# Reordered per-tile side-work schedule: earlier x1 turns, embedding-column matmuls and next-tile turns, with matching waits for the diagonal blocks

A Trainium2 kernel in raw Bass, reviewed for correctness before it was run.

## The reference

~~~python
import numpy as np
import jax
import jax.numpy as jnp
def _softmax(x, axis=-1):
    return jax.nn.softmax(x, axis=axis)
def _gelu(x):
    return jax.nn.gelu(x, approximate=True)
def _silu(x):
    return jax.nn.silu(x)
def _sigmoid(x):
    return jax.nn.sigmoid(x)
def _layernorm(x, axis=-1, eps=1e-05):
    m = jnp.mean(x, axis=axis, keepdims=True)
    v = jnp.var(x, axis=axis, keepdims=True)
    return (x - m) / jnp.sqrt(v + eps)
def _scatter_add(tgt, idx, src, axis=0):
    return tgt.at[idx].add(src)
def _segment_sum(src, seg, n):
    return jax.ops.segment_sum(src, seg, n)
kernel_name = 'mk_dlrm_tower_d1_rec_r8_594f99'
def setup_inputs(seed: int=0):
    np.random.seed(seed)
    _w = jnp.asarray
    def _rec_inputs():
        import jax
        import jax.numpy as jnp
        _tk = jax.random.key(seed)
        dense_ctx = jax.random.normal(jax.random.fold_in(_tk, 190), (1024, 16), jnp.float32)
        ids = jnp.stack([jax.random.randint(jax.random.fold_in(_tk, 200 + f), (1024,), 0, v, jnp.int32) for f, v in enumerate([125000, 125000, 1000, 1250, 125000, 1250, 12500, 1000, 125000, 12500, 125000, 1250, 1250, 125000, 1000, 12500, 1000, 12500, 12500, 1000, 1000, 125000, 12500, 125000, 12500, 125000, 1000, 125000, 1250, 12500, 12500, 1000, 1000, 12500, 1250, 125000, 1250, 12500, 1250])], axis=1)
        tbl_0 = 0.05 * jax.random.normal(jax.random.fold_in(_tk, 500 + 0), (125000, 16), jnp.float32)
        tbl_1 = 0.05 * jax.random.normal(jax.random.fold_in(_tk, 500 + 1), (125000, 16), jnp.float32)
        tbl_2 = 0.05 * jax.random.normal(jax.random.fold_in(_tk, 500 + 2), (1000, 16), jnp.float32)
        tbl_3 = 0.05 * jax.random.normal(jax.random.fold_in(_tk, 500 + 3), (1250, 16), jnp.float32)
        tbl_4 = 0.05 * jax.random.normal(jax.random.fold_in(_tk, 500 + 4), (125000, 16), jnp.float32)
        tbl_5 = 0.05 * jax.random.normal(jax.random.fold_in(_tk, 500 + 5), (1250, 16), jnp.float32)
        tbl_6 = 0.05 * jax.random.normal(jax.random.fold_in(_tk, 500 + 6), (12500, 16), jnp.float32)
        tbl_7 = 0.05 * jax.random.normal(jax.random.fold_in(_tk, 500 + 7), (1000, 16), jnp.float32)
        tbl_8 = 0.05 * jax.random.normal(jax.random.fold_in(_tk, 500 + 8), (125000, 16), jnp.float32)
        tbl_9 = 0.05 * jax.random.normal(jax.random.fold_in(_tk, 500 + 9), (12500, 16), jnp.float32)
        tbl_10 = 0.05 * jax.random.normal(jax.random.fold_in(_tk, 500 + 10), (125000, 16), jnp.float32)
        tbl_11 = 0.05 * jax.random.normal(jax.random.fold_in(_tk, 500 + 11), (1250, 16), jnp.float32)
        tbl_12 = 0.05 * jax.random.normal(jax.random.fold_in(_tk, 500 + 12), (1250, 16), jnp.float32)
        tbl_13 = 0.05 * jax.random.normal(jax.random.fold_in(_tk, 500 + 13), (125000, 16), jnp.float32)
        tbl_14 = 0.05 * jax.random.normal(jax.random.fold_in(_tk, 500 + 14), (1000, 16), jnp.float32)
        tbl_15 = 0.05 * jax.random.normal(jax.random.fold_in(_tk, 500 + 15), (12500, 16), jnp.float32)
        tbl_16 = 0.05 * jax.random.normal(jax.random.fold_in(_tk, 500 + 16), (1000, 16), jnp.float32)
        tbl_17 = 0.05 * jax.random.normal(jax.random.fold_in(_tk, 500 + 17), (12500, 16), jnp.float32)
        tbl_18 = 0.05 * jax.random.normal(jax.random.fold_in(_tk, 500 + 18), (12500, 16), jnp.float32)
        tbl_19 = 0.05 * jax.random.normal(jax.random.fold_in(_tk, 500 + 19), (1000, 16), jnp.float32)
        tbl_20 = 0.05 * jax.random.normal(jax.random.fold_in(_tk, 500 + 20), (1000, 16), jnp.float32)
        tbl_21 = 0.05 * jax.random.normal(jax.random.fold_in(_tk, 500 + 21), (125000, 16), jnp.float32)
        tbl_22 = 0.05 * jax.random.normal(jax.random.fold_in(_tk, 500 + 22), (12500, 16), jnp.float32)
        tbl_23 = 0.05 * jax.random.normal(jax.random.fold_in(_tk, 500 + 23), (125000, 16), jnp.float32)
        tbl_24 = 0.05 * jax.random.normal(jax.random.fold_in(_tk, 500 + 24), (12500, 16), jnp.float32)
        tbl_25 = 0.05 * jax.random.normal(jax.random.fold_in(_tk, 500 + 25), (125000, 16), jnp.float32)
        tbl_26 = 0.05 * jax.random.normal(jax.random.fold_in(_tk, 500 + 26), (1000, 16), jnp.float32)
        tbl_27 = 0.05 * jax.random.normal(jax.random.fold_in(_tk, 500 + 27), (125000, 16), jnp.float32)
        tbl_28 = 0.05 * jax.random.normal(jax.random.fold_in(_tk, 500 + 28), (1250, 16), jnp.float32)
        tbl_29 = 0.05 * jax.random.normal(jax.random.fold_in(_tk, 500 + 29), (12500, 16), jnp.float32)
        tbl_30 = 0.05 * jax.random.normal(jax.random.fold_in(_tk, 500 + 30), (12500, 16), jnp.float32)
        tbl_31 = 0.05 * jax.random.normal(jax.random.fold_in(_tk, 500 + 31), (1000, 16), jnp.float32)
        tbl_32 = 0.05 * jax.random.normal(jax.random.fold_in(_tk, 500 + 32), (1000, 16), jnp.float32)
        tbl_33 = 0.05 * jax.random.normal(jax.random.fold_in(_tk, 500 + 33), (12500, 16), jnp.float32)
        tbl_34 = 0.05 * jax.random.normal(jax.random.fold_in(_tk, 500 + 34), (1250, 16), jnp.float32)
        tbl_35 = 0.05 * jax.random.normal(jax.random.fold_in(_tk, 500 + 35), (125000, 16), jnp.float32)
        tbl_36 = 0.05 * jax.random.normal(jax.random.fold_in(_tk, 500 + 36), (1250, 16), jnp.float32)
        tbl_37 = 0.05 * jax.random.normal(jax.random.fold_in(_tk, 500 + 37), (12500, 16), jnp.float32)
        tbl_38 = 0.05 * jax.random.normal(jax.random.fold_in(_tk, 500 + 38), (1250, 16), jnp.float32)
        _rk = jax.random.fold_in(_tk, 7)
        W_top1 = 0.0606339 * jax.random.normal(jax.random.fold_in(_tk, 801), (272, 512), jnp.float32)
        W_top2 = 0.0441942 * jax.random.normal(jax.random.fold_in(_tk, 802), (512, 256), jnp.float32)
        W_top3 = 0.0625 * jax.random.normal(jax.random.fold_in(_tk, 803), (256, 1), jnp.float32)
        b_top1 = jnp.zeros((512,), jnp.float32)
        b_top2 = jnp.zeros((256,), jnp.float32)
        return (dense_ctx, ids, tbl_0, tbl_1, tbl_2, tbl_3, tbl_4, tbl_5, tbl_6, tbl_7, tbl_8, tbl_9, tbl_10, tbl_11, tbl_12, tbl_13, tbl_14, tbl_15, tbl_16, tbl_17, tbl_18, tbl_19, tbl_20, tbl_21, tbl_22, tbl_23, tbl_24, tbl_25, tbl_26, tbl_27, tbl_28, tbl_29, tbl_30, tbl_31, tbl_32, tbl_33, tbl_34, tbl_35, tbl_36, tbl_37, tbl_38, W_top1, b_top1, W_top2, b_top2, W_top3)
    dense_ctx, ids, tbl_0, tbl_1, tbl_2, tbl_3, tbl_4, tbl_5, tbl_6, tbl_7, tbl_8, tbl_9, tbl_10, tbl_11, tbl_12, tbl_13, tbl_14, tbl_15, tbl_16, tbl_17, tbl_18, tbl_19, tbl_20, tbl_21, tbl_22, tbl_23, tbl_24, tbl_25, tbl_26, tbl_27, tbl_28, tbl_29, tbl_30, tbl_31, tbl_32, tbl_33, tbl_34, tbl_35, tbl_36, tbl_37, tbl_38, W_top1, b_top1, W_top2, b_top2, W_top3 = _rec_inputs()
    def _L0_rec_setup():
        import jax, jax.numpy as jnp
        import numpy as np
        NUM_FIELD = 39
        CIN_SIZE = [128, 128]
        EMBED_DIM = 16
        BATCH = 256
        key = jax.random.key(seed)
        k1, k2, k3 = jax.random.split(key, 3)
        x_emb = jax.random.normal(k1, (BATCH, NUM_FIELD, EMBED_DIM), dtype=jnp.float32)
        W0 = jax.random.normal(k2, (CIN_SIZE[0], NUM_FIELD * NUM_FIELD), dtype=jnp.float32) * 0.02
        W1 = jax.random.normal(k3, (CIN_SIZE[1], CIN_SIZE[0] * NUM_FIELD), dtype=jnp.float32) * 0.02
        return {'x_emb': x_emb, 'W0': W0, 'W1': W1}
    _L0_rec_all = _L0_rec_setup()
    _L0_rec_in = {k: v for k, v in _L0_rec_all.items() if k in ('W0', 'W1')}
    del _L0_rec_all
    return {'dense_ctx': dense_ctx, 'ids': ids, 'tbl_0': tbl_0, 'tbl_1': tbl_1, 'tbl_2': tbl_2, 'tbl_3': tbl_3, 'tbl_4': tbl_4, 'tbl_5': tbl_5, 'tbl_6': tbl_6, 'tbl_7': tbl_7, 'tbl_8': tbl_8, 'tbl_9': tbl_9, 'tbl_10': tbl_10, 'tbl_11': tbl_11, 'tbl_12': tbl_12, 'tbl_13': tbl_13, 'tbl_14': tbl_14, 'tbl_15': tbl_15, 'tbl_16': tbl_16, 'tbl_17': tbl_17, 'tbl_18': tbl_18, 'tbl_19': tbl_19, 'tbl_20': tbl_20, 'tbl_21': tbl_21, 'tbl_22': tbl_22, 'tbl_23': tbl_23, 'tbl_24': tbl_24, 'tbl_25': tbl_25, 'tbl_26': tbl_26, 'tbl_27': tbl_27, 'tbl_28': tbl_28, 'tbl_29': tbl_29, 'tbl_30': tbl_30, 'tbl_31': tbl_31, 'tbl_32': tbl_32, 'tbl_33': tbl_33, 'tbl_34': tbl_34, 'tbl_35': tbl_35, 'tbl_36': tbl_36, 'tbl_37': tbl_37, 'tbl_38': tbl_38, 'W_top1': W_top1, 'b_top1': b_top1, 'W_top2': W_top2, 'b_top2': b_top2, 'W_top3': W_top3, 'L0_rec_W0': _L0_rec_in['W0'], 'L0_rec_W1': _L0_rec_in['W1']}
def reference(dense_ctx, ids, tbl_0, tbl_1, tbl_2, tbl_3, tbl_4, tbl_5, tbl_6, tbl_7, tbl_8, tbl_9, tbl_10, tbl_11, tbl_12, tbl_13, tbl_14, tbl_15, tbl_16, tbl_17, tbl_18, tbl_19, tbl_20, tbl_21, tbl_22, tbl_23, tbl_24, tbl_25, tbl_26, tbl_27, tbl_28, tbl_29, tbl_30, tbl_31, tbl_32, tbl_33, tbl_34, tbl_35, tbl_36, tbl_37, tbl_38, W_top1, b_top1, W_top2, b_top2, W_top3, L0_rec_W0, L0_rec_W1):
    import jax
    import jax.numpy as jnp
    def _L0_rec_ref(x_emb, W0, W1):
        import jax, jax.numpy as jnp
        import numpy as np
        NUM_FIELD = 39
        CIN_SIZE = [128, 128]
        EMBED_DIM = 16
        BATCH = 256
        B, F, D = x_emb.shape
        x = x_emb
        outs = []
        for W in (W0, W1):
            last = x.shape[1]
            inter = (x[:, :, None, :] * x_emb[:, None, :, :]).reshape(B, last * F, D)
            x = jnp.einsum('bid,hi->bhd', inter, W)
            outs.append(x.sum(axis=-1))
        return jnp.concatenate(outs, axis=-1)
    e = jnp.stack([tbl_0[ids[:, 0]], tbl_1[ids[:, 1]], tbl_2[ids[:, 2]], tbl_3[ids[:, 3]], tbl_4[ids[:, 4]], tbl_5[ids[:, 5]], tbl_6[ids[:, 6]], tbl_7[ids[:, 7]], tbl_8[ids[:, 8]], tbl_9[ids[:, 9]], tbl_10[ids[:, 10]], tbl_11[ids[:, 11]], tbl_12[ids[:, 12]], tbl_13[ids[:, 13]], tbl_14[ids[:, 14]], tbl_15[ids[:, 15]], tbl_16[ids[:, 16]], tbl_17[ids[:, 17]], tbl_18[ids[:, 18]], tbl_19[ids[:, 19]], tbl_20[ids[:, 20]], tbl_21[ids[:, 21]], tbl_22[ids[:, 22]], tbl_23[ids[:, 23]], tbl_24[ids[:, 24]], tbl_25[ids[:, 25]], tbl_26[ids[:, 26]], tbl_27[ids[:, 27]], tbl_28[ids[:, 28]], tbl_29[ids[:, 29]], tbl_30[ids[:, 30]], tbl_31[ids[:, 31]], tbl_32[ids[:, 32]], tbl_33[ids[:, 33]], tbl_34[ids[:, 34]], tbl_35[ids[:, 35]], tbl_36[ids[:, 36]], tbl_37[ids[:, 37]], tbl_38[ids[:, 38]]], axis=1)
    z = _L0_rec_ref(e, L0_rec_W0, L0_rec_W1)
    z = z.reshape(z.shape[0], -1)
    h = jnp.concatenate([z, dense_ctx], axis=1)
    h = jnp.maximum(h @ W_top1 + b_top1, 0.0)
    h = jnp.maximum(h @ W_top2 + b_top2, 0.0)
    y = h @ W_top3
    return y
_drawn_inputs = setup_inputs
def setup_inputs(seed=0):
    import zlib
    import numpy as np
    out = dict(_drawn_inputs(seed))
    spreads = {'b_top1': (0.0, 0.1), 'b_top2': (0.0, 0.1)}
    factors = {'tbl_0': 8.0,
     'tbl_1': 8.0,
     'tbl_2': 8.0,
     'tbl_3': 8.0,
     'tbl_4': 8.0,
     'tbl_5': 8.0,
     'tbl_6': 8.0,
     'tbl_7': 8.0,
     'tbl_8': 8.0,
     'tbl_9': 8.0,
     'tbl_10': 8.0,
     'tbl_11': 8.0,
     'tbl_12': 8.0,
     'tbl_13': 8.0,
     'tbl_14': 8.0,
     'tbl_15': 8.0,
     'tbl_16': 8.0,
     'tbl_17': 8.0,
     'tbl_18': 8.0,
     'tbl_19': 8.0,
     'tbl_20': 8.0,
     'tbl_21': 8.0,
     'tbl_22': 8.0,
     'tbl_23': 8.0,
     'tbl_24': 8.0,
     'tbl_25': 8.0,
     'tbl_26': 8.0,
     'tbl_27': 8.0,
     'tbl_28': 8.0,
     'tbl_29': 8.0,
     'tbl_30': 8.0,
     'tbl_31': 8.0,
     'tbl_32': 8.0,
     'tbl_33': 8.0,
     'tbl_34': 8.0,
     'tbl_35': 8.0,
     'tbl_36': 8.0,
     'tbl_37': 8.0,
     'tbl_38': 8.0,
     'L0_rec_W1': 8.0}
    for name, (base, spread) in spreads.items():
        noise = np.random.default_rng([zlib.crc32(name.encode()), seed]).standard_normal(out[name].shape)
        drawn = base * np.exp(spread * noise) if base else spread * noise
        out[name] = jnp.asarray(drawn.astype(out[name].dtype))
    for name, factor in factors.items():
        out[name] = (out[name] * factor).astype(out[name].dtype)
    return out
~~~

## The kernel before

This version passed the check below.

~~~python
from contextlib import ExitStack
import concourse.bass as bass
import numpy as np
from concourse import mybir
F32 = mybir.dt.float32
F32R = mybir.dt.float32r
BF16 = mybir.dt.bfloat16
I32 = mybir.dt.int32
ALU = mybir.AluOpType
ACT = mybir.ActivationFunctionType
B, FIELDS, D, H = 1024, 39, 16, 128
HID1, HID2 = 512, 256
P = 128
BANK = 512
TILES = B // P
COLS = P * D
SHIFTS = 3
CH = SHIFTS * FIELDS
NCH = -(-(FIELDS // 2 + 1) // SHIFTS)
UNITS = 2 * NCH
HALF = COLS // 2
GRP = P // D
QUARTERS = COLS // BANK
GROUPS = BANK // P
FE = FIELDS + 1
A_AT, E_AT = 0, CH
DT = BANK * 2 // P
KT1, MT1 = 3, HID1 // P
MT2 = HID2 // P
NS, NB, NP, NX = 3, 4, 4, 2
HIGH_LEAD = 2
OWN_LAG = 2
def beside_units():
    work = []
    for q in range(QUARTERS):
        work.append((f"x1t{q}", 0, 2 * BANK))
        for g in range(GROUPS):
            work.append((f"g{q * GROUPS + g}", 0, 4 * GRP * FE))
            if g == 0 and q + 1 < QUARTERS:
                work.append(("ecols", q + 1, P))
    work += [(f"turn{n}", 0, DT * P) for n in range(2)] + [(f"a{q}", 0, BANK) for q in range(QUARTERS)]
    work += [("z2", f, 4 * P) for f in range(FIELDS)]
    work += [("h1", m, 4 * KT1 * P) for m in range(MT1)] + [("h2", m, 4 * MT1 * P) for m in range(MT2)]
    work += [("y", 0, 4 * MT2 * P)]
    total, at, units = sum(w for *_, w in work), 0, [[] for _ in range(UNITS)]
    for piece, n, w in work:
        units[(at + w // 2) * UNITS // total].append((piece, n))
        at += w
    return units
BESIDE = beside_units()
LAST_PIECE = {"z2": FIELDS - 1, "h1": MT1 - 1, "h2": MT2 - 1}
PREPARE = ("turn0", "turn1", "a0", "a1", "a2", "a3")
def unit_of(piece, n=0):
    return next(u for u in range(UNITS) if (piece, n) in BESIDE[u])
SPLIT_AT = unit_of("turn0") - 2
def scalar_uses(previous, following):
    pieces = dict.fromkeys(piece for unit in BESIDE for piece, _ in unit if piece != "ecols")
    return [x for x in pieces if (following if x in PREPARE else previous)]
FULL, FINAL = scalar_uses(True, True), scalar_uses(True, False)
assert len(PREPARE) % NS == 0 and len(FULL) % NS == 0 and len(FINAL) % NS == 0
class Step:
    def __init__(self, i, t, kind="full"):
        self.i, self.t = i, t
        self.layer0 = kind != "tail"
        self.previous = kind != "first"
        self.following = kind in ("first", "full")
        self.order = scalar_uses(self.previous, self.following)
        self.before = (len(PREPARE) if kind == "first" else
                       2 * len(PREPARE) + (TILES - 2) * len(FULL) + len(FINAL) if kind == "tail" else
                       i * (2 * len(FULL)) + (2 * len(PREPARE) + (t - 1) * len(FULL)))
    def tile(self, scale, plus):
        return self.i * (2 * scale) + (self.t * scale + plus)
    def count_before(self, use):
        order = FULL if self.layer0 else FINAL
        return self.before + (order.index(use) + 1 - len(order))
    def count(self, use):
        return self.before + (self.order.index(use) + 1)
def slot(s, u, tiles_on=0):
    return ((s.t + tiles_on) * UNITS + u) % NP
class Opening(Step):
    def __init__(self):
        super().__init__(0, -1, "first")
        self.before = 0
def steps(eng, opening, step):
    opening(Opening())
    step(Step(0, 0, "first"))
    with eng.Fori(0, TILES // 2 - 1) as j:
        step(Step(j, 1))
        step(Step(j + 1, 0))
    step(Step(TILES // 2 - 1, 1, "final"))
    step(Step(TILES // 2, 0, "tail"))
def cin_tower(nc, ids, tables, dense_t, w0_ij, w0_ji, w1_t, w_top1, w_top2, w_top3, b_top1, b_top2,
              pick, ident_bf, ident_f, own_rows, out):
    with ExitStack() as ctx:
        def sb(name, shape, dt=F32):
            return ctx.enter_context(nc.sbuf_tensor(name, shape, dt))
        def psum(name, shape):
            return ctx.enter_context(nc.psum_tensor(name, shape, F32))
        def sem(name):
            return ctx.enter_context(nc.semaphore(name))
        pick_sb = sb("pick_sb", [CH, CH + FE], BF16)
        idb = sb("idb", [P, P], BF16)
        idf = sb("idf", [P, P])
        own = sb("own", [P, GRP])
        w0h = sb("w0h", [CH, NCH, H], F32R)
        w0l = sb("w0l", [CH, NCH, H], F32R)
        w1_sb = sb("w1_sb", [H, FIELDS, H])
        wt1 = sb("wt1", [P, KT1, HID1])
        wt2 = sb("wt2", [P, MT1, HID2])
        wt3 = sb("wt3", [P, MT2, P])
        bt1 = sb("bt1", [P, MT1])
        bt2 = sb("bt2", [P, MT2])
        dense_sb = sb("dense_sb", [P, B])
        idx = [sb(f"idx{t}", [P, FIELDS], I32) for t in range(2)]
        emb = [sb(f"emb{t}", [P, FIELDS, D]) for t in range(2)]
        rest = sb("rest", [P, FIELDS, D])
        parts = sb("parts", [P, D, 3, FIELDS], BF16)
        emb_t = [sb(f"emb_t{t}", [CH, P, D], BF16) for t in range(2)]
        opa = [sb(f"opa{t}", [CH, COLS]) for t in range(2)]
        opb = [sb(f"opb{n}", [CH, HALF]) for n in range(NB)]
        prod = [sb(f"prod{n}", [CH, HALF]) for n in range(NP)]
        prod_h = [sb(f"prod_h{n}", [CH, HALF], F32R) for n in range(NP)]
        prod_l = [sb(f"prod_l{n}", [CH, HALF], F32R) for n in range(NP)]
        x1 = sb("x1", [H, COLS])
        x1t = [sb(f"x1t{n}", [P, GROUPS, H]) for n in range(2)]
        ediag = [sb(f"ediag{n}", [P, GROUPS, GRP, FE]) for n in range(2)]
        g_sb = sb("g_sb", [H, FE, P])
        z2 = sb("z2", [H, P])
        h1 = sb("h1", [P, MT1, P])
        h2 = sb("h2", [P, MT2, P])
        y = sb("y", [1, B])
        w0_raw = [prod[n][:, 0:NCH * H].rearrange("p (c h) -> p c h", c=NCH) for n in range(2)]
        w0s = x1[0:CH, 0:NCH * H].rearrange("p (c h) -> p c h", c=NCH)
        x1_ps = psum("x1_ps", [P, COLS])
        s_ps = [psum(f"s_ps{n}", [P, BANK]) for n in range(NS)]
        ecol_ps = psum("ecol_ps", [P, BANK])
        loads = sem("loads")
        pads_ready = sem("pads_ready")
        w0_sum = sem("w0_sum")
        w0_high = sem("w0_high")
        w0_ready = sem("w0_ready")
        idx_ready = [sem(f"idx_ready{t}") for t in range(2)]
        tile_begun = sem("tile_begun")
        gathered = [sem(f"gathered{t}") for t in range(2)]
        part0_ready = sem("part0_ready")
        rest_ready = sem("rest_ready")
        part1_ready = sem("part1_ready")
        part2_ready = sem("part2_ready")
        s_full = sem("s_full")
        s_drained = sem("s_drained")
        a_ready = sem("a_ready")
        b_ready = [sem(f"b_ready{n}") for n in range(NB)]
        multiplied = sem("multiplied")
        high_ready = sem("high_ready")
        low_ready = sem("low_ready")
        unit_done = sem("unit_done")
        x1_ready = sem("x1_ready")
        ecol_full = sem("ecol_full")
        ediag_ready = sem("ediag_ready")
        y_stored = sem("y_stored")
        LOADS = [(pick_sb[:, :], pick.bitcast(BF16)), (idb[:, :], ident_bf.bitcast(BF16)),
                 (w0_raw[0], w0_ij), (w0_raw[1], w0_ji),
                 (idf[:, :], ident_f), (own[:, :], own_rows), (w1_sb[:, :, :], w1_t),
                 (wt2[:, :, :], w_top2.rearrange("(k p) n -> p k n", p=P)),
                 (wt3[:, :, :], w_top3.rearrange("(k p) n -> p k n", p=P)),
                 (bt1[:, :], b_top1), (bt2[:, :], b_top2),
                 (wt1[:, 0:2, :], w_top1[0:2 * P].rearrange("(k p) n -> p k n", p=P)),
                 (wt1[0:D, 2, :], w_top1[2 * P:2 * P + D]), (dense_sb[0:D, :], dense_t)]
        PADDED = 2
        block = ctx.enter_context(nc.Block())
        @block.sync
        def _(sp):
            def opening(_):
                for n, (dst, src) in enumerate(LOADS):
                    if n == len(LOADS) - PADDED:
                        sp.wait_ge(pads_ready, 2)
                    sp.dma_start(dst, src).then_inc(loads, 16)
            def step(s):
                if not s.layer0:
                    return
                for u in range(UNITS):
                    c, half = divmod(u, 2)
                    slot = (s.t * UNITS + u) % NB
                    cols = slice(half * HALF, (half + 1) * HALF)
                    if u == 0:
                        sp.wait_ge(a_ready, s.tile(1, 1))
                    sp.wait_ge(multiplied, s.tile(UNITS, u + 1))
                    for k in range(SHIFTS):
                        shift = SHIFTS * c + k
                        sp.dma_start(opb[slot][k * FIELDS:(k + 1) * FIELDS, :],
                                     opa[s.t][shift:shift + FIELDS, cols]).then_inc(b_ready[slot], 16)
            steps(sp, opening, step)
            tail = Step(TILES // 2, 0, "tail")
            sp.wait_ge(s_drained, tail.count("y") + NS)
            sp.dma_start(out, y[:, :]).then_inc(y_stored, 16)
            sp.wait_ge(y_stored, 16)
        @block.gpsimd
        def _(pool):
            nc.gpsimd.dma_start(idx[0][:, :], ids[0]).then_inc(idx_ready[0], 16)
            with pool.Fori(0, TILES // 2) as j:
                for t in range(2):
                    pool.wait_ge(idx_ready[t], j * 16 + 16)
                    pool.wait_ge(rest_ready, j * 2 + (t + 1))
                    pool.sem_inc(tile_begun, 1)
                    for f in range(FIELDS):
                        nc.gpsimd.indirect_dma_start(emb[t][:, f, :], None, tables[f],
                                                     bass.IndirectOffsetOnAxis(idx[t][:, f:f + 1], 0)
                                                     ).then_inc(gathered[t], 16)
                        if f == FIELDS // 2:
                            pool.wait_ge(rest_ready, j * 2 + (t + 2))
                            pool.sem_inc(tile_begun, 1)
                            nc.gpsimd.dma_start(idx[1 - t][:, :], ids[bass.ds(j * 2 + (t + 1), 1)].rearrange(
                                "a p f -> (a p) f")).then_inc(idx_ready[1 - t], 16)
            pool.wait_ge(idx_ready[0], (TILES // 2 + 1) * 16)
        @block.tensor
        def _(pe):
            def ring(s, use):
                pe.wait_ge(s_drained, s.count(use))
                return s_ps[s.order.index(use) % NS]
            def await_drained(s, use):
                pe.wait_ge(s_drained, s.count(use) + NS)
            def turn(s, half):
                bank = ring(s, f"turn{half}")[:, :].bitcast(BF16)
                if half == 0:
                    for part in (part0_ready, part1_ready, part2_ready):
                        pe.wait_ge(part, s.tile(1, 2))
                for d in range(DT):
                    mm = nc.tensor.transpose(bank[0:CH, d * P:(d + 1) * P],
                                             parts[:, half * DT + d, :, :].rearrange("p a f -> p (a f)"), idb[:, :])
                mm.then_inc(s_full, 1)
            def quarter(t, q):
                return emb_t[t][:, :, :].rearrange("p b d -> p (b d)")[:, q * BANK:(q + 1) * BANK]
            def operand_a(s, q):
                if q == 0:
                    await_drained(s, "turn1")
                nc.tensor.matmul(ring(s, f"a{q}")[0:CH, :], pick_sb[:, A_AT:A_AT + CH], quarter(1 - s.t if s.t >= 0 else 0, q),
                                 start=True, stop=True).then_inc(s_full, 1)
            def unit(s, u):
                c, half = divmod(u, 2)
                pe.wait_ge(low_ready, s.tile(UNITS, u + 1))
                if c == 0:
                    pe.wait_ge(x1_ready, s.tile(NX, half + 1))
                n = slot(s, u)
                passes = ((w0h, prod_h[n]), (w0h, prod_l[n]), (w0l, prod_h[n]))
                for k, (w, x) in enumerate(passes):
                    for q in range(2):
                        mm = nc.tensor.matmul(x1_ps[:, half * HALF + q * BANK:half * HALF + (q + 1) * BANK],
                                              w[:, c, :], x[:, q * BANK:(q + 1) * BANK],
                                              start=(c == 0 and k == 0),
                                              stop=(c == NCH - 1 and k == len(passes) - 1))
                mm.then_inc(unit_done, 1)
            def ecols(s, q):
                t = s.t if q == 0 else 1 - s.t
                pe.wait_ge(ediag_ready, s.tile(QUARTERS, (q or QUARTERS) - QUARTERS + 1))
                for g in range(GROUPS):
                    mm = nc.tensor.matmul(ecol_ps[:, g * FE:(g + 1) * FE], quarter(t, q)[:, g * P:(g + 1) * P],
                                          pick_sb[:, E_AT:E_AT + FE], start=True, stop=True)
                mm.then_inc(ecol_full, 1)
            def x1_turn(s, q):
                pe.wait_ge(x1_ready, s.tile(NX, q // 2 + 1))
                bank = ring(s, f"x1t{q}")
                for g in range(GROUPS):
                    at = (q * GROUPS + g) * P
                    mm = nc.tensor.transpose(bank[:, g * P:(g + 1) * P], x1[:, at:at + P], idf[:, :])
                mm.then_inc(s_full, 1)
            def interact(s, n):
                q, g = divmod(n, GROUPS)
                if g == 0:
                    await_drained(s, f"x1t{q}")
                    pe.wait_ge(ediag_ready, s.tile(QUARTERS, q - QUARTERS + 2))
                nc.tensor.matmul(ring(s, f"g{n}")[:, 0:GRP * FE], x1t[q % 2][:, g, :],
                                 ediag[q % 2][:, g, :, :].rearrange("p b f -> p (b f)"),
                                 start=True, stop=True).then_inc(s_full, 1)
            def layer1(s, f):
                if f == 0:
                    await_drained(s, f"g{QUARTERS * GROUPS - 1}")
                    ring(s, "z2")
                mm = nc.tensor.matmul(s_ps[s.order.index("z2") % NS][:, 0:P], w1_sb[:, f, :], g_sb[:, f, :],
                                      start=(f == 0), stop=(f == FIELDS - 1))
                if f == FIELDS - 1:
                    mm.then_inc(s_full, 1)
            def dense_layer(s, use, needs, w, rows, m, outs):
                if m == 0:
                    await_drained(s, needs)
                    ring(s, use)
                for k, x in enumerate(rows):
                    mm = nc.tensor.matmul(s_ps[s.order.index(use) % NS][:, m * P:(m + 1) * P],
                                          w[:, k, m * P:(m + 1) * P], x,
                                          start=(k == 0), stop=(k == len(rows) - 1))
                if m == outs - 1:
                    mm.then_inc(s_full, 1)
            def beside(s, u):
                for piece, n in BESIDE[u]:
                    if not (s.following if piece in PREPARE else s.previous):
                        continue
                    if piece == "ecols":
                        ecols(s, n)
                    elif piece == "z2":
                        layer1(s, n)
                    elif piece == "h1":
                        dense_layer(s, "h1", "z2", wt1, (g_sb[:, FIELDS, :], z2[:, :],
                                                         dense_sb[:, bass.ds(s.tile(P, -P), P)]), n, MT1)
                    elif piece == "h2":
                        dense_layer(s, "h2", "h1", wt2, [h1[:, k, :] for k in range(MT1)], n, MT2)
                    elif piece == "y":
                        dense_layer(s, "y", "h2", wt3, [h2[:, k, :] for k in range(MT2)], n, 1)
                    elif piece.startswith("x1t"):
                        x1_turn(s, int(piece[3:]))
                    elif piece.startswith("turn"):
                        turn(s, int(piece[4:]))
                    elif piece.startswith("a"):
                        operand_a(s, int(piece[1:]))
                    elif piece.startswith("g"):
                        interact(s, int(piece[1:]))
            def opening(s):
                pe.sem_inc(unit_done, NP)
                pe.wait_ge(loads, 16 * len(LOADS))
                turn(s, 0)
                turn(s, 1)
                for q in range(QUARTERS):
                    operand_a(s, q)
                pe.wait_ge(w0_ready, 1)
            def step(s):
                for u in range(UNITS):
                    if s.layer0:
                        unit(s, u)
                    beside(s, u)
                    if s.layer0 and u == UNITS - 2:
                        ecols(s, 0)
            steps(pe, opening, step)
        @block.scalar
        def _(act):
            def full(s, use):
                act.wait_ge(s_full, s.count(use))
                return s_ps[s.order.index(use) % NS]
            def split(s, n):
                t = 1 - s.t if s.t >= 0 else 0
                if n == 0:
                    whole = s.i + s.t if s.t >= 0 else 0
                    act.wait_ge(gathered[t], whole * (16 * FIELDS) + 16 * FIELDS)
                else:
                    act.wait_ge(rest_ready, s.tile(1, 2 + 2))
                nc.scalar.copy(parts[:, :, n, :], (emb[t] if n == 0 else rest)[:, :, :].rearrange("p f d -> p d f")
                               ).then_inc((part0_ready, part1_ready)[n], 1)
            def turned(s, half):
                t = 1 - s.t if s.t >= 0 else 0
                bank = full(s, f"turn{half}")
                nc.scalar.copy(emb_t[t][:, :, half * DT:(half + 1) * DT].rearrange("p b d -> p d b"),
                               bank[:, :].bitcast(BF16)[0:CH, :].rearrange("p (d b) -> p d b", d=DT)
                               ).then_inc(s_drained, 1)
            def operand_a(s, q):
                t = 1 - s.t if s.t >= 0 else 0
                nc.scalar.copy(opa[t][:, q * BANK:(q + 1) * BANK], full(s, f"a{q}")[0:CH, :]).then_inc(s_drained, 1)
                if q == QUARTERS - 1:
                    act.drain().then_inc(a_ready, 1)
            def high(s, u, tiles_on=0):
                act.wait_ge(multiplied, s.tile(UNITS, tiles_on * UNITS + u + 1 + NB))
                act.wait_ge(unit_done, s.tile(UNITS, tiles_on * UNITS + u + 1))
                n = slot(s, u, tiles_on)
                nc.scalar.copy(prod_h[n][:, :], prod[n][:, :]).then_inc(high_ready, 1)
            def x1_out(s, half):
                act.wait_ge(unit_done, s.tile(UNITS, UNITS - 1 + half + NP))
                cols = slice(half * HALF, (half + 1) * HALF)
                nc.scalar.copy(x1[:, cols], x1_ps[:, cols]).then_inc(x1_ready, 1)
            def g_out(s, n):
                nc.scalar.copy(g_sb[:, :, n * GRP:(n + 1) * GRP].rearrange("p f b -> p b f"),
                               full(s, f"g{n}")[:, 0:GRP * FE].rearrange("p (b f) -> p b f", b=GRP)
                               ).then_inc(s_drained, 1)
            def relu(s, use, dst, bias, outs):
                bank = full(s, use)
                for m in range(outs):
                    a = nc.scalar.activation(dst[:, m, :], bank[:, m * P:(m + 1) * P], ACT.Relu, bias=bias[:, m:m + 1])
                a.then_inc(s_drained, 1)
            def beside(s, u):
                for use in s.order:
                    if unit_of(use, LAST_PIECE.get(use, 0)) != u:
                        continue
                    if use.startswith("x1t"):
                        q = int(use[3:])
                        nc.scalar.copy(x1t[q % 2][:, :, :].rearrange("p g h -> p (g h)"), full(s, use)[:, :]
                                       ).then_inc(s_drained, 1)
                    elif use.startswith("g"):
                        g_out(s, int(use[1:]))
                    elif use.startswith("turn"):
                        turned(s, int(use[4:]))
                    elif use.startswith("a"):
                        operand_a(s, int(use[1:]))
                    elif use == "z2":
                        nc.scalar.copy(z2[:, :], full(s, use)[:, 0:P]).then_inc(s_drained, 1)
                    elif use == "h1":
                        relu(s, use, h1, bt1, MT1)
                    elif use == "h2":
                        relu(s, use, h2, bt2, MT2)
                    elif use == "y":
                        nc.scalar.copy(y[:, bass.ds(s.tile(P, -P), P)], full(s, use)[0:1, 0:P]).then_inc(s_drained, 1)
            def opening(s):
                act.sem_inc(s_drained, NS)
                act.sem_inc(x1_ready, NX)
                split(s, 0)
                split(s, 1)
                act.wait_ge(w0_sum, 1)
                nc.scalar.copy(w0h[:, :, :], w0s).then_inc(w0_high, 1)
                for half in range(2):
                    turned(s, half)
                for q in range(QUARTERS):
                    operand_a(s, q)
                for u in range(HIGH_LEAD):
                    high(s, u, 1)
            def step(s):
                for u in range(UNITS):
                    if s.layer0 and u + HIGH_LEAD < UNITS:
                        high(s, u + HIGH_LEAD)
                    elif s.layer0 and s.following:
                        high(s, u + HIGH_LEAD - UNITS, 1)
                    if s.following and u == SPLIT_AT:
                        split(s, 0)
                    if s.following and u == SPLIT_AT + 1:
                        split(s, 1)
                    beside(s, u)
                    if s.layer0 and u >= UNITS - 2:
                        x1_out(s, u - (UNITS - 2))
            steps(act, opening, step)
        @block.vector
        def _(dve):
            def split(s, n):
                if n == 0:
                    t = 1 - s.t if s.t >= 0 else 0
                    dve.wait_ge(part0_ready, s.tile(1, 2))
                    nc.vector.tensor_tensor(rest[:, :, :], emb[t][:, :, :],
                                            parts[:, :, 0, :].rearrange("p d f -> p f d"),
                                            ALU.subtract).then_inc(rest_ready, 1)
                else:
                    dve.wait_ge(part1_ready, s.tile(1, 2))
                    nc.vector.tensor_tensor(parts[:, :, 2, :], rest[:, :, :].rearrange("p f d -> p d f"),
                                            parts[:, :, 1, :], ALU.subtract).then_inc(part2_ready, 1)
            def multiply(s, u):
                half, n = u % 2, s.t * UNITS + u
                if s.previous or u >= NP:
                    dve.wait_ge(low_ready, s.tile(UNITS, u + 1 - NP))
                dve.wait_ge(b_ready[n % NB], s.i * (2 * UNITS // NB * 16 * SHIFTS) + (n // NB + 1) * 16 * SHIFTS)
                nc.vector.tensor_tensor(prod[n % NP][:, :], opa[s.t][:, half * HALF:(half + 1) * HALF],
                                        opb[n % NB][:, :], ALU.mult).then_inc(multiplied, 1)
            def low(s, u, tiles_on=0):
                at = tiles_on * UNITS + u
                dve.wait_ge(unit_done, s.tile(UNITS, at + 1))
                dve.wait_ge(high_ready, s.tile(UNITS, at + 1))
                n = slot(s, u, tiles_on)
                nc.vector.tensor_tensor(prod_l[n][:, :], prod[n][:, :], prod_h[n][:, :].bitcast(F32),
                                        ALU.subtract).then_inc(low_ready, 1)
            def own_blocks(s, q):
                dve.wait_ge(s_drained, (s.count(f"x1t{q - 1}") if q else
                                        s.count_before(f"g{QUARTERS * GROUPS - 1}")) + NS)
                dve.wait_ge(ecol_full, s.tile(QUARTERS, q - QUARTERS + 1))
                shape = [P, GROUPS, GRP, FIELDS]
                cols = ecol_ps[:, 0:GROUPS * FE].rearrange("p (g f) -> p g f", g=GROUPS)[:, :, 0:FIELDS]
                nc.vector.tensor_tensor(ediag[q % 2][:, :, :, 0:FIELDS], cols.unsqueeze(2).to_broadcast(shape),
                                        own[:, :].unsqueeze(1).unsqueeze(3).to_broadcast(shape),
                                        ALU.mult).then_inc(ediag_ready, 1)
            def opening(s):
                dve.sem_inc(multiplied, NB)
                dve.sem_inc(rest_ready, 2)
                dve.sem_inc(ediag_ready, 1)
                nc.vector.memset(wt1[:, KT1 - 1, :], 0.0).then_inc(pads_ready, 1)
                nc.vector.memset(dense_sb[:, :], 0.0).then_inc(pads_ready, 1)
                dve.wait_ge(loads, 16 * len(LOADS))
                nc.vector.tensor_tensor(w0s, w0_raw[0], w0_raw[1], ALU.add).then_inc(w0_sum, 1)
                for n in range(2):
                    nc.vector.tensor_copy(ediag[n][:, :, :, FIELDS],
                                          own[:, :].unsqueeze(1).to_broadcast([P, GROUPS, GRP]))
                split(s, 0)
                split(s, 1)
                dve.wait_ge(w0_high, 1)
                nc.vector.tensor_tensor(w0l[:, :, :], w0s, w0h[:, :, :].bitcast(F32),
                                        ALU.subtract).then_inc(w0_ready, 1)
            def step(s):
                for u in range(UNITS):
                    if s.layer0:
                        multiply(s, u)
                    if u:
                        if s.layer0:
                            low(s, u - 1)
                    elif s.previous:
                        low(s, UNITS - 1, -1)
                    for q in range(QUARTERS):
                        if s.previous and u == (unit_of("ecols", q) + OWN_LAG if q else 0):
                            own_blocks(s, q)
                    if s.following and u == SPLIT_AT + HIGH_LEAD:
                        split(s, 0)
                    if s.following and u == SPLIT_AT + HIGH_LEAD + 1:
                        split(s, 1)
            steps(dve, opening, step)
def _constants():
    one = 0x3F80
    part_field = np.arange(CH) % FIELDS
    wanted = [np.arange(CH) % FIELDS, np.arange(FE)]
    pick = np.where(part_field[:, None] == np.concatenate(wanted)[None, :], one, 0).astype(np.uint16)
    own_rows = (np.arange(P)[:, None] // D == np.arange(GRP)[None, :]).astype(np.float32)
    return {"pick": pick, "ident_bf": np.where(np.eye(P) == 1, one, 0).astype(np.uint16),
            "ident_f": np.eye(P, dtype=np.float32), "own_rows": own_rows}
def _pair_weights(w0):
    w = w0.reshape(H, FIELDS, FIELDS)
    ij = np.zeros((CH, NCH, H), w0.dtype)
    ji = np.zeros((CH, NCH, H), w0.dtype)
    i = np.arange(FIELDS)
    for t in range(NCH):
        for k in range(SHIFTS):
            s = SHIFTS * t + k
            rows = slice(k * FIELDS, (k + 1) * FIELDS)
            j = (i + s) % FIELDS
            ij[rows, t] = w[:, i, j].T
            if 0 < s < FIELDS // 2:
                ji[rows, t] = w[:, j, i].T
    return ij, ji
def kernel(**inputs):
    import concourse.bacc as bacc
    from concourse.bass_utils import run_bass_kernel_spmd
    a = {k: np.ascontiguousarray(v) for k, v in inputs.items()}
    arrays = {"ids": np.pad(a["ids"], ((0, P), (0, 0))).reshape(TILES + 1, P, FIELDS)}
    arrays |= {f"tbl_{f}": a[f"tbl_{f}"] for f in range(FIELDS)}
    arrays["dense_t"] = np.ascontiguousarray(a["dense_ctx"].T)
    arrays["w0_ij"], arrays["w0_ji"] = _pair_weights(a["L0_rec_W0"])
    arrays["w1_t"] = np.ascontiguousarray(a["L0_rec_W1"].reshape(H, H, FIELDS).transpose(1, 2, 0))
    arrays |= {"w_top1": a["W_top1"], "w_top2": a["W_top2"], "w_top3": np.pad(a["W_top3"], ((0, 0), (0, P - 1))),
               "b_top1": np.ascontiguousarray(a["b_top1"].reshape(MT1, P).T),
               "b_top2": np.ascontiguousarray(a["b_top2"].reshape(MT2, P).T)}
    arrays |= _constants()
    nc = bacc.Bacc("TRN2", target_bir_lowering=False, num_devices=1)
    ap = {k: nc.dram_tensor(k, v.shape, mybir.dt.from_np(v.dtype), kind="ExternalInput").ap()
          for k, v in arrays.items()}
    out = nc.dram_tensor("score", (1, B), F32, kind="ExternalOutput").ap()
    tables = [ap.pop(f"tbl_{f}") for f in range(FIELDS)]
    cin_tower(nc, tables=tables, out=out, **ap)
    r = run_bass_kernel_spmd(nc, [arrays], core_ids=[0])
    return r.results[0]["score"].reshape(B, 1)
~~~

## The change

The change rearranges the work that runs beside the layer-0 units so that TensorE waits less on the other engines. The x1 transpose and the embedding-column matmul for quarter q+1 are issued before quarter q's interactions, and the two next-tile turns are interleaved with the last quarter's interactions. The quarter-0 column matmul for the following step moves from unit 12 to unit 9. The Vector engine's waits before it rewrites `ediag` are adjusted to the new order.

~~~diff
--- before.py
+++ after.py
@@ -30,16 +30,17 @@
 NS, NB, NP, NX = 3, 4, 4, 2
 HIGH_LEAD = 2
 OWN_LAG = 2
 def beside_units():
-    work = []
+    work = [("x1t0", 0, 2 * BANK)]
     for q in range(QUARTERS):
-        work.append((f"x1t{q}", 0, 2 * BANK))
+        if q + 1 < QUARTERS:
+            work += [("ecols", q + 1, P), (f"x1t{q + 1}", 0, 2 * BANK)]
         for g in range(GROUPS):
+            if q == QUARTERS - 1 and g < 2:
+                work.append((f"turn{g}", 0, DT * P))
             work.append((f"g{q * GROUPS + g}", 0, 4 * GRP * FE))
-            if g == 0 and q + 1 < QUARTERS:
-                work.append(("ecols", q + 1, P))
-    work += [(f"turn{n}", 0, DT * P) for n in range(2)] + [(f"a{q}", 0, BANK) for q in range(QUARTERS)]
+    work += [(f"a{q}", 0, BANK) for q in range(QUARTERS)]
     work += [("z2", f, 4 * P) for f in range(FIELDS)]
     work += [("h1", m, 4 * KT1 * P) for m in range(MT1)] + [("h2", m, 4 * MT1 * P) for m in range(MT2)]
     work += [("y", 0, 4 * MT2 * P)]
     total, at, units = sum(w for *_, w in work), 0, [[] for _ in range(UNITS)]
@@ -51,8 +52,9 @@
 LAST_PIECE = {"z2": FIELDS - 1, "h1": MT1 - 1, "h2": MT2 - 1}
 PREPARE = ("turn0", "turn1", "a0", "a1", "a2", "a3")
 def unit_of(piece, n=0):
     return next(u for u in range(UNITS) if (piece, n) in BESIDE[u])
+ECOLS0_AT = UNITS - 5
 SPLIT_AT = unit_of("turn0") - 2
 def scalar_uses(previous, following):
     pieces = dict.fromkeys(piece for unit in BESIDE for piece, _ in unit if piece != "ecols")
     return [x for x in pieces if (following if x in PREPARE else previous)]
@@ -324,9 +326,9 @@
                 for u in range(UNITS):
                     if s.layer0:
                         unit(s, u)
                     beside(s, u)
-                    if s.layer0 and u == UNITS - 2:
+                    if s.layer0 and u == ECOLS0_AT:
                         ecols(s, 0)
             steps(pe, opening, step)
         @block.scalar
         def _(act):
@@ -447,9 +449,9 @@
                 n = slot(s, u, tiles_on)
                 nc.vector.tensor_tensor(prod_l[n][:, :], prod[n][:, :], prod_h[n][:, :].bitcast(F32),
                                         ALU.subtract).then_inc(low_ready, 1)
             def own_blocks(s, q):
-                dve.wait_ge(s_drained, (s.count(f"x1t{q - 1}") if q else
+                dve.wait_ge(s_drained, (s.count(f"x1t{q}") if q >= 2 else
                                         s.count_before(f"g{QUARTERS * GROUPS - 1}")) + NS)
                 dve.wait_ge(ecol_full, s.tile(QUARTERS, q - QUARTERS + 1))
                 shape = [P, GROUPS, GRP, FIELDS]
                 cols = ecol_ps[:, 0:GROUPS * FE].rearrange("p (g f) -> p g f", g=GROUPS)[:, :, 0:FIELDS]
~~~

## The check

The check is the build for the chip, then a run in the instruction-level simulator with its race detector on. The run must end, and the outputs must be finite and agree with the reference within bounds. The ways it can end:

A. it passes
B. a data race: two accesses to the same memory (SBUF, PSUM or DRAM) that nothing orders, a PSUM bank conflict among them
C. a semaphore race: a wait that different increments can meet, or an increment or clear that is not ordered with a wait and can change what the wait sees
D. deadlock or hang: instructions wait on each other for ever, whether the build finds the cycle, the simulator stops, or the run times out
E. NaN or inf turns up in an output or on the way
F. wrong values: finite, but they differ from the reference by more than the check allows
G. a read of memory that was never written or still holds another tile's data, or an access out of bounds
H. the build refuses the kernel: no space, an operand or instruction that the hardware rules do not allow, or a check of the builder such as low-precision accumulation
I. the chip stops the program with an error

## The review, before the run

T = 2i + t is the step number. The work still totals 60288, about 4306 per unit.

**New placement.**
- Unit 0: x1t0, ecols1, x1t1, g0, g1.
- Unit 1: g2, g3, ecols2, x1t2.
- Unit 2: g4–g6.
- Unit 3: g7, ecols3, x1t3, g8, g9.
- Unit 4: g10, g11, turn0, g12.
- Unit 5: turn1, g13, g14.
- Unit 6: g15, a0–a3, first z2 pieces.

From a0 onward nothing moves. `SPLIT_AT` becomes 2, and `own_blocks` 0–3 run at Vector u = 0, 2, 3, 5.

**Ring of three banks.** Orders hold 30, 24 and 6 uses, all multiples of `NS`. TensorE, ScalarE and `s.order` derive from the same `BESIDE`, so `s_full` and `s_drained` stay in step. `before` is 12 at T=1, 192 at the final step and 216 at the tail, matching the uses issued.

**`ediag` reuse (least trusted).**
- q=2 rewrites `ediag[0]`, read by g0–g3. It waits for x1t2 drained, and x1t2 follows g3.
- q=3 rewrites `ediag[1]`, read by g4–g7. It waits for x1t3, which follows g7.
- q=0 and q=1 wait for the previous step's g15. In FULL that is index 21. At T=7 the wait is 192+22−30+3 = 187, and T=6's g15 drain gives 162+22+3 = 187.
- The tail uses FINAL, index 19: 216+20−24+3 = 215 = 192+20+3.
- At T=1 the wait is 7, already met, with no earlier reader.

**`ecol_ps`.** `ediag_ready` starts at 1 and stands at 4T−3 entering step T≥1. ecols1, 2, 3 wait for 4T−2, 4T−1, 4T, meaning own_blocks 0, 1, 2 have read the bank. ecols0 at unit 9 waits for 4T+1, after own_blocks 3 at u=5. At T=0 the initial 1 satisfies it. `ecol_full` waits of 4T+q−3 match the increments. Unit 9 falls inside the z2 accumulation, but `ecol_ps` is another bank, so z2's partial sum is untouched (the Trainium skill, "PSUM — Partial Sum Buffer": a starting matmul clears bits in its own bank only).

**`x1t` pair.** x1t2 overwrites `x1t[0]` after g3, and x1t3 overwrites `x1t[1]` after g7, both behind `s_full`. The next step's x1t0 and x1t1 come after the previous g15. `x1_ready` of 2T+1 covers quarters 0 and 1, and 2T+2 covers the others.

**`emb_t`.** `turned` in step T overwrites `emb_t[1-t]`, which ecols1–3 of that step read. ecols3 (unit 3) precedes turn0 (unit 4) on TensorE, and ScalarE waits for turn0's `s_full`. ecols0 reads `emb_t[t]`, not rewritten until step T+1.

**`parts`, `rest`, `emb`.** The semaphore chain is unchanged. ScalarE rewrites `parts` only after the previous `turned` calls saw `s_full`.

**Deadlock trace.**
- own_blocks(1) at Vector u=2 needs only ecols1, which needs own_blocks(0). `high(2)` and `high(3)` follow.
- ecols2 (unit 1) needs own_blocks(1). x1t2 then drains at ScalarE u=1.
- own_blocks(2) at Vector u=3 needs that drain. ScalarE u=1's `high(3)` needs only `multiply(3)`, issued before own_blocks(2).
- ScalarE u=2's `high(4)` needs Vector u=4, which follows own_blocks(2).
- ScalarE u=3 needs `multiply(5)` and `rest_ready` (Vector u=4), both before own_blocks(3). It then drains x1t3, releasing own_blocks(3) and `split(1)`.
- turn0 in unit 4 needs `part2_ready` from Vector u=5, the same one-unit lag as before. g12 needs own_blocks(3), also u=5.
- - `low(u)` needs only unit u−4 from TensorE, besides ScalarE's `high(u)`, so the Vector engine can lead TensorE far enough.
- The gather for tile T+1 needs only tile T's `rest`, from step T−1.
- The first, final and tail steps are subsets and close the same way.

**Build and numerics.** Shapes, dtypes, allocations and arithmetic are unchanged, and the three assertions hold.

Chances: A 93%, B 2%, C 1%, D 2%, E 0.3%, F 1%, G 0.3%, H 0.3%, I 0.1%.

Forecast: A

## The result

The version passed the check.

## Which parts matter

Each of these was run through the same check:

- the change without its part at lines 34 to 41 (from `work = []`) of the kernel before: deadlocked ("DeadlockException: Deadlock detected! / simulate(): machine quiescent with 5 timeline(s) still parked — deadlock: /   core 0 I-193: parked on SemWait { wait: SyncWait { sync_type: semaphore, id: 121, ant_name: Some("multiplied"), wait_mode: sem_ge_reg, wait_value: None, wait_reg: Some("SP_tmp_190") }, receive_overhead_ns: 0 }")
- the change without its part at lines 451 to 451 (from `dve.wait_ge(s_drained, (s.count(f"x1t{q - 1}") if q else`) of the kernel before: passed the check

## Why

It holds because the new piece order and the waits in `own_blocks` fit each other. T is the step number.

**A place with no slack: Vector against ScalarE.** ScalarE at unit u issues `high(s, u + HIGH_LEAD)` before `beside(s, u)`. With `HIGH_LEAD = 2`, a drain in unit u needs the Vector engine's `multiply(u + 2)`. Vector issues `multiply(s, u)` before `own_blocks` in the same unit. So an `own_blocks` at Vector unit v may wait for a drain of unit u only if u + 2 ≤ v.

In the new schedule x1t2 sits in unit 1 and `own_blocks(2)` at v = 3. x1t3 sits in unit 3 and `own_blocks(3)` at v = 5. Both meet the bound exactly. For x1t2, `high(3)` waits for `multiplied` at 14T + 8. The initial 4, 14 per earlier step and the four multiplies 0–3 give just that, before `own_blocks(2)`.

**The run that keeps the old `work` list shows the slip.** With it, x1t2 falls in unit 3, while `own_blocks(2)` stands at Vector unit 4 (ecols2 in unit 2, plus `OWN_LAG`).

- Vector, unit 4, in code order: `multiply(4)`, `low(3)`, then `own_blocks(2)`, which waits for x1t2 to drain. `multiply(5)` comes later.
- ScalarE, unit 3, in code order: `high(5)`, then the x1t2 copy. `high(5)` waits for `multiplied` at 14T + 10, but only 14T + 9 has been posted.

ScalarE therefore waits for Vector's `multiply(5)`, and Vector waits for ScalarE's x1t2 copy. This first arises at T = 1, because T = 0 has no `own_blocks`. By the count, SP then parks at its unit 9, which needs 24 against 23. The message shows a SemWait on "multiplied" with a register value, which agrees. It does not print the other four waiters or the trip, so the cycle comes from the code.

**`ediag` reuse.** `own_blocks(2)` overwrites `ediag[0]`, which g0–g3 read, and `own_blocks(3)` overwrites `ediag[1]`, which g4–g7 read. Two waits cover this in the new order. One is the changed line, `s.count(f"x1t{q}") if q >= 2`. The other is the untouched `dve.wait_ge(ecol_full, s.tile(QUARTERS, q - QUARTERS + 1))`.

TensorE issues ecols2 after g3 and ecols3 after g7. Its matmuls complete in program order (the Trainium skill, "TensorE: Matmul & The Clock Gate"). So `ecol_full` at 4T − 1 and 4T already means those reads are over.

The run with the old `own_blocks` wait passed. For q = 2 and q = 3 that wait asks only for x1t1 or x1t2, each ahead of the group whose reads matter. The changed line is thus not what keeps this version correct. An order that put ecols2 before g3, with x1t1 still ahead of g0, would make that old wait insufficient; not run.

**`ecol_ps`.** `ecols` waits on `ediag_ready`, so it does not overwrite columns still being read. `ecols(s, 0)` at unit 9 needs 4T + 1, which `own_blocks(3)` at Vector unit 5 posts for T ≥ 1 and the opening's `sem_inc` posts for T = 0.

**`emb_t`.** `turned` rewrites `emb_t[1 - t]`, which ecols1–3 read. ecols3 is in unit 3, turn0 in unit 4, and `turned` waits for turn0's `s_full`. Moving turn0 ahead of ecols3 would remove that order; not run.

**Not settled.** No run isolates `ECOLS0_AT`, and none shows whether the new order is faster.

## On a chip

The pass leaves the speed of the new order open, and nothing shown measures it. On a chip, two engines in one PSUM bank and quadrant at once raise an error (the Trainium skill, "PSUM — Partial Sum Buffer"); for `ecol_ps`, the code's `ediag_ready` and `ecol_full` waits keep TensorE and the Vector engine apart.

## The review in hindsight

The forecast was right. The deciding step was in the deadlock trace: "ScalarE u=1's `high(3)` needs only `multiply(3)`, issued before own_blocks(2)", with its counterpart for `multiply(5)` and own_blocks(3). The deadlocked run breaks exactly this relation, with `high(5)` at ScalarE unit 3 and own_blocks(2) at Vector unit 4.

Two weaknesses remain. The review never said that both cases have zero slack, and it named `ediag` reuse as least trusted while the lag between units was the tighter spot.

It also rested the q=2 and q=3 reuse on the x1t2 and x1t3 drains alone. The next line, the `ecol_full` wait, already orders those writes behind g3 and g7, because ecols2 and ecols3 follow them on TensorE. The run with the old wait passed, so the drain wait the review relied on is sufficient but not needed here.

## What to carry to other kernels

When work is moved between units of a software pipeline, write each cross-engine wait as an inequality of unit numbers that includes how far one engine runs ahead, and look for the cases met with equality. A later wait value and the new issue order may be safe only together, so check the wait against the order it will really meet. Before crediting one wait with protecting a buffer, see whether a neighbouring semaphore, from an engine whose instructions complete in order, already covers the same reads.
